# A change to a kernel

A Trainium2 kernel in raw Bass. Each change is traced through the code before it is run; then its result is given, and at the end why.

## The kernel

This version passes the check below. Parts that the changes do not touch are left out, as marked.

~~~python
from contextlib import ExitStack
import concourse.bass as bass
from concourse import mybir
F32 = mybir.dt.float32
F32R = mybir.dt.float32r
BF16 = mybir.dt.bfloat16
I32 = mybir.dt.int32
U32 = mybir.dt.uint32
ALU = mybir.AluOpType
ACT = mybir.ActivationFunctionType
AX = mybir.AxisListType
P = 128
# ... lines 13 to 19 left out
THRESHOLD_BITS, DIGIT = 30, 2
BASE, TOP = 16512, 229344
EARLY_PAIR, LATE_SPLIT = 8, 8
FIRST_DIRECT = (4, 3, 3, 3, 2, 2, 2, 2)
# ... lines 24 to 31 stand in the diff
    blocks = []
    def block(units, k):
# ... lines 34 to 54 left out
def direct_pieces(n, units, pieces):
    if n < len(FIRST_DIRECT):
        return FIRST_DIRECT[n]
# ... lines 58 to 64 stand in the diff
    passes = len(SPLIT_TERMS) * C
    order, slots = [], {}
    starts = [min(n for n in range(LAST) if UPB * bb in blocks[n][0]) for bb in range(B)]
    ends_at = {v: max(n for n in range(LAST) if v in blocks[n][0]) for v in range(UNITS)}
    def at_slots(base, places, stages):
        for place, steps in zip(places, stages, strict=True):
            slots.setdefault(base + place, []).extend(steps)
# ... lines 72 to 74 left out
                *[[("feat", v, co)] for co in range(C)]]
    def tail(v):
# ... lines 77 to 83 stand in the diff
    def down_ends(v):
        steps = [("down_end", v, half) for half in range(2)]
# ... lines 86 to 89 left out
    first = pre(0)
    for steps in first[:2]:
# ... lines 92 to 96 left out
    for steps in first[2:5]:
        order.extend(steps)
    order += [("txt_bias", co) for co in range(C)]
    for steps in first[5:]:
        order.extend(steps)
    at_slots(0, (0, 0, 1, 2, 2, 3, 3, 4, 5), pre(1))
# ... lines 103 to 108 stand in the diff
        at_slots(before, (20, 21, 22, 23, 24, 24, 25, 26, 26), pre(early))
        at_slots(before, (27, 28, 30, 31, 32, 32, 33, 34, 34), pre(late))
        base, early, late = starts[bb], early - UPB, late - UPB
        at_slots(base, (-1, 0, 1, 3, 4, 5, 6, 7, 9, 9, 10, 11, 13, 11, 12, 14), tail(early))
        at_slots(base, (-1, 1, 2, 3, 6, 7, 8, 8, 12, 12, 14, 15, 16, 15, 16, 17), tail(late))
        for v in ([early - UPB, late - UPB] if bb > 1 else []):
            at_slots(base, (3, 5), probs_of(v))
    base = ends_at[va] + 1
# ... lines 117 to 122 stand in the diff
            v, m = UPB * (bb - 1) + i // M, i % M
            n = begin + int(step * i)
# ... lines 125 to 127 left out
    def add(n):
# ... lines 129 to 141 left out
    def fill(n=1):
        for _ in range(n):
            if filler:
                order.extend(filler.pop(0))
    def late_ffn(v):
        steps = []
# ... lines 148 to 155 left out
    def split(name, ex, h):
        return [("split_hi", name, ex, h), ("split_lo", name, ex, h)]
    end = tail(vb)
    end[7] = [("y_guess", vb), ("y_newton_last", vb)]
    ended = []
    def fill_chain(n):
        for _ in range(n):
# ... lines 163 to 202 stand in the diff
        order += up(0, m)
    for ex in range(E):
        for m in range(M):
# ... lines 206 to 210 left out
            if m < M - 1:
                order.append(("e_down", ex, m))
            else:
# ... lines 214 to 252 stand in the diff
    B, S, D = x.shape
    T = ctx_rows.shape[1]
    E, _, H = W1.shape
    C = D // P
    M = H // P
    TOK = BANK
    J = TOK // P
    UPB = S // TOK
    UNITS = B * UPB
    NTOK = B * S
    NT = NTOK // P
    CAP = max(MIN_CAP, int(CAP_FACTOR * NTOK / E))
    A = CAP // P
    G = 4
    I = -(-T // G)
    R = G * I
    ZB, XB, UR = 4, 6, 4
    WIDTH = UPB * TOK
    JT = P // E
    NH = NT // JT
    HC = 4
    NL = 3
    CANDIDATES = (1 << DIGIT) - 1
    assert D % P == 0 and CAP == TOK and I <= 32 and NT % JT == 0 and NH == 2 and UNITS % 2 == 0 and P % E == 0
    with ExitStack() as ctx:
        cursor = [BASE]
        def sb(name, shape, dt=F32, at=None):
            n = 1
            for k in shape[1:]:
                n *= k
            where = cursor[0] if at is None else at
            if at is None:
                cursor[0] += -(-n * (2 if dt == BF16 else 4) // 32) * 32
            return nc.alloc_sbuf_tensor_at(name, shape, dt, offset=where)
        gate_sb = sb("gate_sb", [P, C, E])
        gate_cols = sb("gate_cols", [P, C, 32])
        bs2_rep = sb("bs2_rep", [P, D])
# ... lines 290 to 294 left out
        ident = sb("ident", [P, P])
        ones = sb("ones", [P, P])
# ... lines 297 to 299 left out
        fold = sb("fold", [P, 32])
        iota_slot = sb("iota_slot", [P, P])
        iota_a = sb("iota_a", [P, A])
        tok_part = sb("tok_part", [P, 2])
        tok_tile = sb("tok_tile", [P, NT])
# ... lines 305 to 315 left out
        scale = sb("scale", [P, 2, J])
# ... lines 317 to 322 left out
        probs = sb("probs", [P, NT, E])
        pt = sb("pt", [P, NH * P])
        eq = sb("eq", [P, NH * P])
        gt = sb("gt", [P, NH * P])
        scan = sb("scan", [P, 2, NH * P])
# ... lines 328 to 330 left out
        candidate = sb("candidate", [P, CANDIDATES], I32)
        steps_of = sb("steps_of", [P, THRESHOLD_BITS // DIGIT, CANDIDATES], I32)
        turns_of = sb("turns_of", [P, THRESHOLD_BITS // DIGIT, CANDIDATES], I32)
# ... lines 334 to 339 stand in the diff
        z = sb("z", [P, ZB, G * C * TOK])
        feat = sb("feat", [P, 2, C, WIDTH])
# ... lines 342 to 356 left out
        x_at = cursor[0]
        x_ring = sb("x_ring", [P, XB, J, D])
        u = sb("u", [P, UR, TOK])
        assert cursor[0] <= TOP, cursor[0]
        cursor[0] = first
        w1_s = [sb("w1_s0", [P, 2, C, H], F32R)]
# ... lines 363 to 374 stand in the diff
        slot_a = sb("slot_a", [P, NT, E])
# ... lines 376 to 383 stand in the diff
        w2_s.append(sb("w2_s1", [P, 2, M, D], F32R, at=ws1_at + 2 * C * H * 4))
        unit_bytes = J * D * 4
# ... lines 386 to 392 stand in the diff
        row = setup[:, 2560:2560 + 3 * B * R].rearrange("p (v b r) -> p v b r", v=3, b=B)
        mask_i = setup[:, 2560 + 3 * B * R:2560 + 3 * B * R + B * T].bitcast(I32)
# ... lines 395 to 398 left out
        va, vb = UNITS - 2, UNITS - 1
# ... lines 400 to 402 left out
        SUM = {0: (4, 5), 1: (0, 1)}
        out_rows = out.rearrange("b s d -> (b s) d")
        passes = len(SPLIT_TERMS) * C
        blocks = tanh_blocks(B, UPB, C, T, G)
# ... lines 407 to 413 stand in the diff
            "rho_out": lambda v: RHO[v % 2], "att_shift": lambda v: MISC[0], "y_turned": lambda v, c: MISC[c],
            "logits_out": lambda v: MISC[0], "logits_shift": lambda v: MISC[1], "gelu": lambda v, m: UP[m % 2],
            "down_end": lambda v, half: DOWN[half], "probs_out": lambda hf: MISC[hf], "decide": lambda bit: TOTAL,
# ... lines 417 to 423 stand in the diff
            if kind in BY_DMA:
                continue
# ... lines 426 to 432 left out
        def done(*step):
            name, n = at[step]
            return done_sem[name], n
        def signal(*step):
            return done_sem[at[step][0]]
        def semaphore(name):
            return ctx.enter_context(nc.semaphore(name))
        bank_empty = [done_sem[f"bank{i}_empty"] for i in range(8)]
        loaded = {name: semaphore(f"ld_{name}") for name in
                  ["w", "ctx", "ws", "b1", "bs1", "b", "Wcw", "Wcb", "w_col", "mask", "bcw", "bcb", "gate", "bs2",
                   "ws1", "ws2", "b2", *(f"x{v}" for v in range(UNITS)),
                   *(f"{name}_{ex}" for name in ("w1", "w2") for ex in range(E))]}
        xn2_stored = [semaphore(f"xn2_stored{v}") for v in range(UNITS)]
        stored = [semaphore(f"stored{v}") for v in range(UNITS)]
# ... lines 447 to 453 stand in the diff
                       ("b", b.rearrange("a (c p) -> (a c) p", p=P)),
                       ("Wcw", Wcw.rearrange("a (c p) -> (a c) p", p=P)),
# ... lines 456 to 466 left out
        def feat_of(units, c):
            first = units[0] % UPB * TOK
# ... lines 469 to 476 stand in the diff
        @block.sync
        def _(e):
            e.dma_start(x_ring[:, 0], x_rows(0)).then_inc(loaded["x0"], 16)
            e.dma_start(w_sb[:], W.rearrange("(c p) d -> p c d", p=P)).then_inc(loaded["w"], 16)
            e.dma_start(ctx_sb, ctx_rows.rearrange("b t d -> t b d")).then_inc(loaded["ctx"], 16)
            e.dma_start(ws_sb[:], Ws.rearrange("(c p) d -> p c d", p=P)).then_inc(loaded["ws"], 16)
            for name, src in vec_sources:
                e.dma_start(vec_rows[col[name]:col[name] + src.shape[0], :], src).then_inc(loaded[name], 16)
            e.dma_start(mask_i, ctx_mask.rearrange("b t -> (b t)").partition_broadcast(P)).then_inc(loaded["mask"], 16)
            e.dma_start(bc[:, 0:1], bcw.partition_broadcast(P)).then_inc(loaded["bcw"], 16)
            e.dma_start(bc[:, 1:2], bcb.partition_broadcast(P)).then_inc(loaded["bcb"], 16)
            e.dma_start(gate_sb[:], gate.rearrange("(c p) e -> p c e", p=P)).then_inc(loaded["gate"], 16)
            e.dma_start(bs2_rep[:], bs2.partition_broadcast(P)).then_inc(loaded["bs2"], 16)
# ... lines 490 to 495 stand in the diff
                kind, args = step[0], step[1:]
                if kind == "store_xn2":
# ... lines 498 to 501 left out
                elif kind == "store_out":
# ... lines 503 to 506 left out
                    e.dma_start(rows.rearrange("(j p) d -> p j d", p=P), x_ring[:, v % XB]).then_inc(stored[v], 16)
                elif kind == "load_x":
                    v, = args
                    e.wait_ge(stored[v - XB], 16)
                    e.dma_start(x_ring[:, v % XB], x_rows(v)).then_inc(loaded[f"x{v}"], 16)
# ... lines 512 to 535 stand in the diff
            sums, begun = {}, set()
            left = {(v, r): sum(p[0] == r for units, _, pieces in blocks if v in units for p in pieces)
# ... lines 538 to 547 left out
            for step in order:
# ... lines 549 to 655 left out
                elif kind == "down":
                    v, m, first, end = args
# ... lines 658 to 671 left out
                elif kind == "total":
                    bit, = args
# ... lines 674 to 700 left out
                elif kind == "fold":
                    ex, = args
                    e.wait_ge(*done("listed", ex))
                    e.matmul(take(SLOTS)[:, 0:V * A], picked[:], fold[:, 0:V * A], start=True,
                             stop=True).then_inc(signal(*step), 1)
                elif kind == "g_turn":
                    ex, c = args
                    e.wait_ge(gathered[ex % 2], 16 * A * (ex // 2 + 1))
                    turn_four(take(MISC[c]), xg[:, ex % 2], c).then_inc(signal(*step), 1)
                elif kind == "e_up":
                    ex, m = args
                    k = ex % 2
# ... lines 713 to 720 stand in the diff
                            ins = e.matmul(dst[:], w1_s[k][:, i, c, m * P:(m + 1) * P], xg_s[:, k, j, c, :],
                                           start=c == 0 and n == 0, stop=c == C - 1 and n == 2)
                    ins.then_inc(signal(*step), 1)
                elif kind in ("e_down", "e_sum"):
                    ex, n = args
# ... lines 726 to 733 stand in the diff
                            sums_of = [take(bank) for bank in SUM[k]]
                        else:
# ... lines 736 to 742 stand in the diff
                        part = sums_of[a // 2][:, a % 2 * D:(a % 2 + 1) * D]
# ... lines 744 to 748 left out
        def _(e):
            for step in order:
                kind, args = step[0], step[1:]
                if kind == "tanh":
# ... lines 753 to 755 left out
                    whole = len(pieces) - direct_pieces(n, units, pieces)
# ... lines 757 to 767 left out
                    part = z[:, n % ZB, 0:whole * width]
# ... lines 769 to 796 left out
                elif kind == "split_hi":
                    name, ex, h = args
                    raw, parts = halves(name, ex, h)
# ... lines 800 to 835 left out
                elif kind == "e_out":
# ... lines 837 to 842 left out
                    e.activation(y[:, ex % 2, a, :], bank[:, a % 2 * D:(a % 2 + 1) * D], ACT.Identity,
                                 scale=score[:, ex % NL, a:a + 1]).then_inc(signal(*step), 1)
        @block.gpsimd
        def _(e):
            linked = 0
            def link(ins):
                nonlocal linked
                linked += 1
                ins.then_inc(pool_link, 1)
            e.memset(ident[:], 0.0).then_inc(consts, 1)
            e.wait_ge(consts, 1)
            e.affine_select(out=ident[:], in_=ident[:], compare_op=ALU.not_equal, fill=1.0, base=0, pattern=[[-1, P]],
                            channel_multiplier=1).then_inc(consts, 1)
            e.memset(ones[:], 1.0).then_inc(consts, 1)
            e.memset(spare[:], 0.0).then_inc(consts, 1)
# ... lines 858 to 863 stand in the diff
                   allow_small_or_imprecise_dtypes=True).then_inc(consts, 1)
            e.iota(tok_part[:], [[0, 2]], base=0, channel_multiplier=1,
                   allow_small_or_imprecise_dtypes=True).then_inc(consts, 1)
            e.iota(tok_tile[:], [[1, NT]], base=0, channel_multiplier=0,
                   allow_small_or_imprecise_dtypes=True).then_inc(consts, 1)
            for step in order:
                kind, args = step[0], step[1:]
                if kind in ("x_newton", "y_newton"):
                    v, = args
                    if kind == "x_newton":
                        ve, ry, ra = x_ve, x_ry[:, v], x_ra
                        e.wait_ge(*done("x_guess", v))
                    else:
                        ve, ry, ra = y_ve, y_ry[:, v % 2], y_ra
# ... lines 878 to 895 left out
                elif kind == "earlier":
# ... lines 897 to 900 left out
                    for place in range(THRESHOLD_BITS // DIGIT):
                        for i in range(CANDIDATES):
                            e.memset(steps_of[:, place, i:i + 1], (i + 1) << (place * DIGIT))
# ... lines 904 to 943 stand in the diff
                            e.wait_ge(xn2_stored[v], 16)
                    elif ex > 1:
                        e.wait_ge(*done("g_turn", ex - 2, C - 1))
                    for a in range(A):
                        where = bass.IndirectOffsetOnAxis(idx[:, ex % NL, a:a + 1].bitcast(U32), 0)
                        e.indirect_dma_start(xg[:, ex % 2, a, :], None, xn2_dram[:, :], where).then_inc(gathered[ex % 2], 16)
                elif kind == "scatter":
                    ex, = args
                    if ex == 0:
                        for v in range(UNITS):
                            e.wait_ge(stored[v], 16)
                    else:
                        e.wait_ge(scattered, 16 * A * ex)
                    for a in range(A):
                        where = bass.IndirectOffsetOnAxis(idx[:, ex % NL, a:a + 1].bitcast(U32), 0)
# ... lines 959 to 963 left out
        def _(e):
            linked = 0
            def link(ins):
                nonlocal linked
                linked += 1
                ins.then_inc(vector_link, 1)
# ... lines 970 to 977 left out
            for step in order:
# ... lines 979 to 1156 left out
                elif kind == "y_newton_last":
                    v, = args
                    ve, ry, ra = y_ve, y_ry[:, v % 2], y_ra
                    e.wait_ge(*done("y_guess", v))
# ... lines 1161 to 1171 stand in the diff
                    v, = args
                    e.wait_ge(*done("y_newton" if v < vb else "y_newton_last", v))
                    if v > 1:
                        e.wait_ge(*done("y_turn", v - 2, C - 1))
# ... lines 1176 to 1190 stand in the diff
                    e.wait_ge(*done("y_turn", v, c))
                    if v >= 2:
                        e.wait_ge(*done("logits", v - 2))
                        e.wait_ge(*done(*final["up", v - 2, M - 1]))
# ... lines 1195 to 1212 left out
                elif kind == "router":
# ... lines 1214 to 1217 left out
                    e.wait_ge(vector_link, linked)
                    link(e.reciprocal(inverse, total))
                    e.wait_ge(vector_link, linked)
                    e.tensor_tensor(probs[:, v * J:(v + 1) * J, :], lg[:, v], inverse.unsqueeze(2).broadcast_to([P, J, E]),
                                    ALU.mult).then_inc(signal(*step), 1)
# ... lines 1223 to 1229 stand in the diff
                                                     scalar=shift[:, v, j:j + 1], in1=xs, op0=ALU.add, op1=ALU.add)
                    ins.then_inc(signal(*step), 1)
                elif kind == "probs_out":
                    hf, = args
                    e.wait_ge(*done("probs_turn", hf))
                    e.tensor_copy(pt[:, hf * P:(hf + 1) * P], banks[MISC[hf]][:, 0:P]).then_inc(signal(*step), 1)
                elif kind == "count":
                    bit, = args
                    if bit == THRESHOLD_BITS - DIGIT:
# ... lines 1239 to 1248 stand in the diff
                    bit, = args
                    e.wait_ge(*done("total", bit))
                    e.scalar_tensor_tensor(out=reached[:], in0=tot_ps[:, 0:CANDIDATES], scalar=float(CAP),
                                           in1=turns_of[:, bit // DIGIT, :], op0=ALU.is_ge, op1=ALU.mult).then_inc(signal(*step), 1)
                    e.wait_ge(*done("decide", bit))
                    e.tensor_tensor(digit[:], reached[:, 0:1], reached[:, 1:2], ALU.bitwise_xor)
                    link(e.tensor_tensor(cur[:], reached[:, 2:3], cur[:], ALU.bitwise_xor))
                    e.wait_ge(vector_link, linked)
                    link(e.tensor_tensor(cur[:], digit[:], cur[:], ALU.bitwise_xor))
                    e.wait_ge(vector_link, linked)
# ... lines 1259 to 1268 stand in the diff
                        part = slice(hf * P, (hf + 1) * P)
                        ins = e.tensor_tensor_scan(scan[:, 1, part], eq[:, part], eq[:, part], 0.0, ALU.add, ALU.bypass)
# ... lines 1271 to 1274 left out
                elif kind == "ranked":
# ... lines 1276 to 1278 left out
                    for hf in range(NH):
                        part = slice(hf * P, (hf + 1) * P)
# ... lines 1281 to 1285 left out
                elif kind == "slots":
# ... lines 1287 to 1294 left out
                    e.wait_ge(vector_link, linked)
                    link(e.tensor_copy(slot_c[:].rearrange("p t e -> p (t e)"), eq[:].bitcast(I32)))
                    link(e.tensor_copy(slot_a[:].rearrange("p t e -> p (t e)"), gt[:].bitcast(I32)))
# ... lines 1298 to 1307 stand in the diff
                    e.tensor_tensor(pick[:, :, 0:V * A].rearrange("p t (v a) -> p t v a", v=V),
                                    in_tile[:].unsqueeze(2).broadcast_to([P, NT, V, A]),
                                    vals[:, :, ex, :].unsqueeze(3).broadcast_to([P, NT, V, A]),
                                    ALU.mult).then_inc(signal(*step), 1)
                elif kind == "mark_slots":
                    ex, q = args
                    tiles = slice(q * NT // 4, (q + 1) * NT // 4)
# ... lines 1315 to 1338 left out
                elif kind == "g_lo":
# ... lines 1340 to 1342 left out
                    e.tensor_tensor(xg_s[:, ex % 2, 1, c, :], banks[MISC[c]][:], hi.bitcast(F32),
                                    ALU.subtract).then_inc(signal(*step), 1)
                elif kind == "e_lo":
                    ex, m = args
# ... lines 1347 to 1352 stand in the diff
                    raw, parts = halves(name, ex, h)
                    e.wait_ge(*done("split_hi", name, ex, h))
                    e.tensor_tensor(parts[1], raw, parts[0].bitcast(F32), ALU.subtract).then_inc(signal(*step), 1)
# ... lines 1356 to 1358 left out
def kernel(**inputs):
# ... lines 1360 to 1364 left out
    arrays, args = {}, []
    for name in _INS:
        a = _np.ascontiguousarray(inputs[name])
        arrays[f"in_{name}_dram"] = a
        args.append(nc.dram_tensor(f"in_{name}_dram", a.shape, _mybir.dt.from_np(a.dtype), kind="ExternalInput").ap())
    shape = tuple(inputs['x'].shape)
    out = nc.dram_tensor("out_0_dram", shape, _mybir.dt.float32, kind="ExternalOutput").ap()
    xn2 = nc.dram_tensor("xn2_dram", (shape[0] * shape[1], shape[2]), _mybir.dt.float32, kind="Internal").ap()
# ... lines 1373 to 1375 left out
~~~

## The check

Each version is built for the chip and then run in the instruction-level simulator with its race detector on. The run must end, and the outputs must be finite and agree with the reference within bounds. A version can fail by a data race, a semaphore race, a deadlock, NaN or inf, wrong values, a read of memory that it has not written, or a refusal by the build. The simulator fills memory that was never written with NaN and refuses most reads of bytes that still belong to an earlier tile. The race detector takes semaphore waits and drains, with what follows from them, as order. Queue order serves between TensorE's matmuls and transposes, except in the row-tile case below; on another engine it does not order a compute instruction's write after an earlier compute instruction's read, whatever the distance. It also counts as data races, when nothing orders them, two engines on one PSUM bank and 32-partition quadrant, reads included; two matmuls from different row tiles of one tiling mode into one bank and quadrant; and two Pool instructions in which different Q7 cores both read or both write the same 16 partitions, the cores being counted from each operand's start partition. A wait on an engine's compute instruction covers its earlier compute instructions. Most reads of SBUF or PSUM bytes last written under another tensor's name are refused, padding included.

## Change 1, to the kernel above

~~~diff
--- before.py
+++ after.py
@@ -24,8 +24,9 @@
 AHEAD = 3
 LAG = 2
 BY_VECTOR = ("down_end", "store_out", "load_x")
-B2_ROWS = 33
-LIST_FILL = (2, 3)
+B2_ROWS, B2_LOW = 64, 32
+LIST_FILL = 2
+PIECES = (4, 2)
 SPLIT_TERMS = ((1, 0), (0, 1), (0, 0))
 def tanh_blocks(B, UPB, C, T, G):
     rows = -(-T // G)
@@ -58,7 +59,7 @@
     if len(units) > 1:
         return 1 if n % 3 == 0 and len(pieces) > 2 else 0
     return 1
-def work_order(blocks, B, UPB, C, M, J, E, A, XB, NH):
+def work_order(blocks, B, UPB, C, M, J, E, A, XB, NH, NT):
     UNITS = B * UPB
     LAST = len(blocks)
     va, vb = UNITS - 2, UNITS - 1
@@ -77,7 +78,7 @@
         return [[("rho_out", v)], [("rho_turn", v)], [("att_shift", v)], [("att_exp", v)], [("weigh", v, 0)],
                 [("weigh", v, 1), ("gate_in", v)], [("gates", v)], [("y_guess", v), ("y_newton", v)],
                 [("y_norm", v), ("store_xn2", v)], [("y_turn", v, c) for c in range(C)],
-                *[[("y_turned", v, c)] for c in range(C)], [("whole", v)], [("logits", v)],
+                *[[("y_turned", v, c)] for c in range(C)], [("whole", v, j) for j in range(J)], [("logits", v)],
                 [("logits_out", v), ("logits_turn", v)], [("logits_shift", v)]]
     def probs_of(v):
         return [[("logits_exp", v)], [("router", v)]]
@@ -103,6 +104,7 @@
     at_slots(0, (4, 5, 5, 6, 7), [[("wide",)], [("wide_project", i) for i in range(2)], [("wide_out", 0), ("wide_out", 1)],
                                   [("reps",)], [("router_consts",), ("earlier",)]])
     at_slots(0, (9, 11), [[("split_ws1", c)] for c in range(C)])
+    at_slots(0, (8,), [[("split_b2",)]])
     for bb in range(1, B):
         early, late = UPB * bb, UPB * bb + 1
         before = starts[bb - 1]
@@ -117,6 +119,7 @@
     at_slots(base, (-1, 0, 1, 2, 3, 4, 5, 6, 8, 8, 9, 10, 10, 10, 11, 11), tail(va))
     for v in (va - 2, va - 1):
         at_slots(base, (2, 5), probs_of(v))
+    at_slots(base, (5,), [[("values", 0, NT - 2 * J)]])
     for bb in range(1, B):
         begin, step = (starts[bb] + 15, 2.0) if bb + 1 < B else (starts[bb] + 14, 1.6)
         for i in range(2 * M):
@@ -163,40 +166,68 @@
             steps = filler.pop(0)
             ended.extend(step for step in steps if step[0] in BY_VECTOR)
             order.extend(step for step in steps if step[0] not in BY_VECTOR)
-    order += [*end[0], *end[1], *end[2], ("att_exp", vb), ("logits_exp", va)]
+    order += [*end[0], *end[1], ("load_w1", 0), ("load_w2", 0), *end[2], ("att_exp", vb), ("logits_exp", va)]
     fill_chain(1)
     order += [*end[4], *end[5], *end[6], *end[7]]
     fill_chain(3)
-    order += [("exp_again",), *end[8], *end[9], *ended]
+    first_split = [("split_hi", name, 0, h) for name in ("w1", "w2") for h in range(PIECES[0])]
+    beside = [[("split_lo", *step[1:])] for step in first_split] + [[step] for step in end[12]]
+    order += [("exp_again",), *end[8], *end[9], *first_split, *ended]
     fill(1)
-    order += [*end[10], *end[11], *end[13], *end[12], ("router", va)]
+    order += [*end[10], *end[11], *end[13], ("router", va)]
     fill(1)
-    order += [*end[14], *end[15], ("logits_exp", vb), ("router", vb)]
-    order += [("values",), ("load_w1", 0), ("load_w2", 0)]
-    order += [step for name in ("w1", "w2") for h in range(2) for step in split(name, 0, h)]
-    order += [("load_w1", 1), ("load_w2", 1), ("b2_rows",), ("load_b2",), ("split_b2",)]
+    order += [*end[14], *end[15], ("logits_exp", vb), ("router", vb), ("values", NT - 2 * J, NT)]
     for hf in range(NH):
         order += [("probs_turn", hf), ("probs_out", hf)]
+    order += [("load_w1", 1), ("load_w2", 1)]
     for bit in range(THRESHOLD_BITS - DIGIT, -1, -DIGIT):
         order += [("count", bit), ("total", bit)]
         fill(2)
-        order.append(("decide", bit))
+        order += [*(beside.pop(0) if beside else []), ("decide", bit)]
     order += [("masks",), ("ranks",), ("rank_total",)]
     fill(2)
     order += [("offsets",), ("ranked",)]
     order.append(("slots_turn",))
     fill()
     order.append(("slots",))
-    for ex in range(2):
-        order.append(("mark", ex))
-        fill(LIST_FILL[ex])
-        for q in range(4):
-            order += [("mark_slots", ex, q), ("list", ex, q)]
-        order += [("listed", ex), ("fold", ex), ("folded", ex), ("gather", ex)]
+    order.append(("mark", 0))
+    fill(LIST_FILL)
+    for q in range(4):
+        order += [("mark_slots", 0, q), ("list", 0, q)]
+    order += [("listed", 0), ("fold", 0), ("folded", 0), ("gather", 0), ("mark", 1), ("mark_slots", 1, 0), ("mark_slots", 1, 1)]
     def turn_gathered(ex):
         return [step for c in range(C) for step in (("g_turn", ex, c), ("g_hi", ex, c), ("g_lo", ex, c))]
     def up(ex, m):
         return [("e_up", ex, m), ("e_gelu", ex, m), ("e_hi", ex, m), ("e_lo", ex, m)]
+    def listing(ex, *parts):
+        steps = []
+        for part in parts:
+            if part == "fold":
+                steps += [("fold", ex), ("folded", ex), ("gather", ex)]
+            elif part == "list":
+                steps += [*(("list", ex, q) for q in range(4)), ("listed", ex)]
+            elif part == "mark":
+                steps.append(("mark", ex))
+            else:
+                steps.append(("mark_slots", ex, part))
+        return steps if ex < E else []
+    def beside_experts(ex, m):
+        steps, after = [], ex + 1 < E
+        at_split = {0: ("w1", 0), 1: ("w1", 1), 4: ("w2", 0), 5: ("w2", 1)}
+        if ex == 0:
+            if m < 3:
+                steps += listing(1, *((2,), (3, "list"), ("fold",))[m])
+            elif m < 7:
+                steps += listing(2, *(("mark", 0), (1, 2), (3, "list"), ("fold",))[m - 3])
+        elif m < 6:
+            steps += listing(ex + 2, *(("mark",), (0,), (1,), (2, 3), ("list",), ("fold",))[m])
+        if after and m in at_split:
+            steps += split(at_split[m][0], ex + 1, at_split[m][1])
+        if m == (5 if ex == 0 else 2) and after:
+            steps += turn_gathered(ex + 1)
+        if ex + 2 < E and m in (1, 5):
+            steps.append(("load_w1" if m == 1 else "load_w2", ex + 2))
+        return steps
     fill(len(filler))
     order += turn_gathered(0)
     for m in range(LAG):
@@ -214,39 +245,7 @@
                 for half in range(A // 2):
                     order += [("e_sum", ex, half), ("e_out", ex, 2 * half), ("e_out", ex, 2 * half + 1)]
                 order.append(("scatter", ex))
-            after, next_but_one = ex + 1 < E, ex + 2 < E
-            if m == 0:
-                if after:
-                    order += split("w1", ex + 1, 0)
-                if next_but_one:
-                    order.append(("mark", ex + 2))
-            elif m == 1:
-                if after:
-                    order += split("w1", ex + 1, 1)
-                if next_but_one:
-                    order += [("load_w1", ex + 2), ("mark_slots", ex + 2, 0)]
-            elif m == 2:
-                if next_but_one:
-                    order.append(("mark_slots", ex + 2, 1))
-                if after:
-                    order += turn_gathered(ex + 1)
-            elif m == 3:
-                if next_but_one:
-                    order += [("mark_slots", ex + 2, 2), ("mark_slots", ex + 2, 3)]
-            elif m == 4:
-                if next_but_one:
-                    order += [("list", ex + 2, q) for q in range(4)]
-                if after:
-                    order += split("w2", ex + 1, 0)
-                if next_but_one:
-                    order.append(("listed", ex + 2))
-            elif m == 5:
-                if next_but_one:
-                    order.append(("fold", ex + 2))
-                if after:
-                    order += split("w2", ex + 1, 1)
-                if next_but_one:
-                    order += [("load_w2", ex + 2), ("folded", ex + 2), ("gather", ex + 2)]
+            order += beside_experts(ex, m)
     return order
 def xattn_moe_kernel(nc, x, ctx_rows, ctx_mask, Ws, W, w, b, Wcw, bcw, Wcb, bcb,
                      gate, W1, b1, W2, b2, Ws1, bs1, Ws2, bs2, out, xn2_dram):
@@ -334,6 +333,13 @@
         cnt = sb("cnt", [P, CANDIDATES])
         off = sb("off", [P, 4])
         picked = sb("picked", [P, P])
+        V = 5
+        pick = sb("pick", [P, NT, 32], BF16)
+        vals = sb("vals", [P, NT, E, V], BF16)
+        rest = scan[:, 1, :].rearrange("p (t e) -> p t e", e=E)
+        b2_raw = eq[0:B2_ROWS, :]
+        b2_s = sb("b2_s", [B2_ROWS, D], F32R)
+        b2_row = sb("b2_row", [B2_ROWS, E], F32R)
         idx = sb("idx", [P, NL, A], I32)
         score = sb("score", [P, NL, A])
         first = cursor[0]
@@ -363,12 +369,8 @@
         w2_s = [sb("w2_s0", [P, 2, M, D], F32R)]
         w1_raw = sb("w1_raw", [P, C, H])
         w2_raw = sb("w2_raw", [P, M, D])
-        V = 5
         onehot = sb("onehot", [P, NT, P], BF16)
-        pick = sb("pick", [P, NT, 32], BF16)
         in_tile = sb("in_tile", [P, NT, A], BF16)
-        vals = sb("vals", [P, NT, E, V], BF16)
-        rest = sb("rest", [P, NT, E])
         found = sb("found", [P, V, A])
         slot_i = sb("slot_i", [P, NT * E], I32)
         slot_c = sb("slot_c", [P, NT, E], BF16)
@@ -376,8 +378,6 @@
         hid = sb("hid", [P, HC, TOK])
         hid_s = sb("hid_s", [P, HC, 2, TOK], F32R)
         y = sb("y", [P, 2, A, D])
-        b2_s = sb("b2_s", [B2_ROWS, E * D], F32R)
-        one_rows = sb("one_rows", [B2_ROWS, P], F32R)
         assert cursor[0] <= early_end, (cursor[0], early_end)
         xg_s = sb("xg_s", [P, 2, 2, C, TOK], F32R, at=tr_at)
         w1_s.append(sb("w1_s1", [P, 2, C, H], F32R, at=ws1_at))
@@ -386,7 +386,6 @@
         assert ws1_at + 2 * (C * H + M * D) * 4 <= x_at + 2 * unit_bytes
         assert [v % XB for v in (UNITS - 2, UNITS - 1)] == [0, 1]
         xg = sb("xg", [P, 2, A, D], at=x_at + 2 * unit_bytes)
-        b2_raw = sb("b2_raw", [B2_ROWS, E * D], at=x_at + 4 * unit_bytes)
         ctx_sb = setup[0:T, 0:B * D].rearrange("p (b d) -> p b d", b=B)
         txt_t = setup[:, B * D:B * D + C * B * T].rearrange("p (c n) -> p c n", c=C)
         wide = setup[:, 2048:2048 + 2 * C * P].rearrange("p (v c m) -> p v c m", v=2, c=C)
@@ -407,7 +406,7 @@
         LAST = len(blocks)
         batch_end = [max(n for n in range(LAST) if blocks[n][0][0] // UPB == bb) for bb in range(B)]
         unit_end = [max(n for n in range(LAST) if v in blocks[n][0]) for v in range(UNITS)]
-        order = work_order(blocks, B, UPB, C, M, J, E, A, XB, NH)
+        order = work_order(blocks, B, UPB, C, M, J, E, A, XB, NH, NT)
         EMPTIES = {
             "vec_out": lambda: UP[0], "txt_t": lambda c: DOWN[c], "txt_bias": lambda co: UP[co],
             "wide_out": lambda i: DOWN[i], "x_turned": lambda v, c: MISC[c], "feat": lambda v, co: MISC[co],
@@ -417,7 +416,7 @@
             "offsets": lambda: TOTAL, "slots": lambda: MISC[0], "listed": lambda ex: LIST,
             "folded": lambda ex: SLOTS, "g_lo": lambda ex, c: MISC[c], "e_gelu": lambda ex, m: UP[m % 2],
         }
-        BY_DMA = ("load_x", "load_w1", "load_w2", "load_b2", "store_xn2", "store_out", "gather", "scatter")
+        BY_DMA = ("load_x", "load_w1", "load_w2", "store_xn2", "store_out", "gather", "scatter")
         count, at = {}, {}
         for step in order:
             kind, args = step[0], step[1:]
@@ -445,9 +444,10 @@
         xn2_stored = [semaphore(f"xn2_stored{v}") for v in range(UNITS)]
         stored = [semaphore(f"stored{v}") for v in range(UNITS)]
         gathered = [semaphore(f"gathered{k}") for k in range(2)]
+        first_gathered = [semaphore(f"first_gathered{a}") for a in range(A)]
         scattered = semaphore("scattered")
         consts = semaphore("consts")
-        CONSTS = 11
+        CONSTS, B2_CLEAR = 13, 8
         vector_link, pool_link = semaphore("vector_link"), semaphore("pool_link")
         vec_sources = [("b1", b1.rearrange("e (m p) -> (e m) p", p=P)),
                        ("bs1", bs1.rearrange("(m p) -> m p", p=P)),
@@ -469,8 +469,10 @@
             return feat[:, units[0] // UPB % 2, c, first:first + len(units) * TOK]
         def halves(name, ex, h):
             raw, parts = (w1_raw, w1_s[ex % 2]) if name == "w1" else (w2_raw, w2_s[ex % 2])
-            n = raw.shape[1] // 2
-            return raw[:, h * n:(h + 1) * n], [parts[:, i, h * n:(h + 1) * n] for i in range(2)]
+            n = C * H // PIECES[ex > 0]
+            part = slice(h * n, (h + 1) * n)
+            return (raw[:].rearrange("p a b -> p (a b)")[:, part],
+                    [parts[:, i].rearrange("p a b -> p (a b)")[:, part] for i in range(2)])
         def down_of(ex, m):
             return ("e_down", ex, m) if m < M - 1 else ("e_sum", ex, A // 2 - 1)
         block = ctx.enter_context(nc.Block())
@@ -490,6 +492,9 @@
             e.dma_start(x_ring[:, 1], x_rows(1)).then_inc(loaded["x1"], 16)
             e.dma_start(ws1_raw, Ws1.rearrange("(c p) h -> p c h", p=P)).then_inc(loaded["ws1"], 16)
             e.dma_start(ws2_sb[:], Ws2.rearrange("(m p) d -> p m d", p=P)).then_inc(loaded["ws2"], 16)
+            e.wait_ge(consts, B2_CLEAR)
+            for first in (0, B2_LOW):
+                e.dma_start(b2_raw[first:first + E, :], b2).then_inc(loaded["b2"], 16)
             for v in range(2, XB):
                 e.dma_start(x_ring[:, v], x_rows(v)).then_inc(loaded[f"x{v}"], 16)
             for step in order:
@@ -512,24 +517,16 @@
                 elif kind == "load_w1":
                     ex, = args
                     if ex == 0:
-                        e.wait_ge(*done("router", vb))
                         e.wait_ge(*done("tanh", LAST - 1))
                         e.wait_ge(*done("rho", LAST - 1))
-                        e.wait_ge(*done("y_turned", vb, C - 1))
-                        e.wait_ge(xn2_stored[vb], 16)
                     else:
-                        e.wait_ge(*done("split_lo", "w1", ex - 1, 1))
+                        e.wait_ge(*done("split_lo", "w1", ex - 1, PIECES[ex > 1] - 1))
                     e.dma_start(w1_raw[:], W1[ex].rearrange("(c p) h -> p c h", p=P)).then_inc(loaded[f"w1_{ex}"], 16)
                 elif kind == "load_w2":
                     ex, = args
                     if ex > 0:
-                        e.wait_ge(*done("split_lo", "w2", ex - 1, 1))
+                        e.wait_ge(*done("split_lo", "w2", ex - 1, PIECES[ex > 1] - 1))
                     e.dma_start(w2_raw[:], W2[ex].rearrange("(m p) d -> p m d", p=P)).then_inc(loaded[f"w2_{ex}"], 16)
-                elif kind == "load_b2":
-                    e.wait_ge(*done("b2_rows"))
-                    for row_of in (0, B2_ROWS - 1):
-                        e.dma_start(b2_raw[row_of:row_of + 1, :],
-                                    b2.rearrange("e d -> (e d)").unsqueeze(0)).then_inc(loaded["b2"], 16)
         @block.tensor
         def _(e):
             used = [0] * 8
@@ -705,7 +702,11 @@
                              stop=True).then_inc(signal(*step), 1)
                 elif kind == "g_turn":
                     ex, c = args
-                    e.wait_ge(gathered[ex % 2], 16 * A * (ex // 2 + 1))
+                    if ex:
+                        e.wait_ge(gathered[ex % 2], 16 * A * (ex // 2 + ex % 2))
+                    else:
+                        for a in range(A):
+                            e.wait_ge(first_gathered[a], 16)
                     turn_four(take(MISC[c]), xg[:, ex % 2], c).then_inc(signal(*step), 1)
                 elif kind == "e_up":
                     ex, m = args
@@ -713,8 +714,7 @@
                     if m == 0:
                         e.wait_ge(*done("g_lo", ex, 0))
                         e.wait_ge(*done("g_lo", ex, C - 1))
-                        e.wait_ge(*done("split_lo", "w1", ex, 0))
-                        e.wait_ge(*done("split_lo", "w1", ex, 1))
+                        e.wait_ge(*done("split_lo", "w1", ex, PIECES[ex > 0] - 1))
                     dst = take(UP[m % 2])
                     for c in range(C):
                         for n, (i, j) in enumerate(SPLIT_TERMS):
@@ -726,8 +726,7 @@
                     m = n if kind == "e_down" else M - 1
                     k, h = ex % 2, m % HC
                     if m == 0:
-                        e.wait_ge(*done("split_lo", "w2", ex, 0))
-                        e.wait_ge(*done("split_lo", "w2", ex, 1))
+                        e.wait_ge(*done("split_lo", "w2", ex, PIECES[ex > 0] - 1))
                         if ex == 0:
                             e.wait_ge(*done("split_b2"))
                         if ex < 2:
@@ -736,7 +735,7 @@
                             e.wait_ge(*done("e_out", ex - 2, A - 1))
                             sums_of = [banks[bank] for bank in SUM[k]]
                         for a in range(A):
-                            e.matmul(sums_of[a // 2][:, a % 2 * D:(a % 2 + 1) * D], one_rows[:], b2_s[:, ex * D:(ex + 1) * D],
+                            e.matmul(sums_of[a // 2][:, a % 2 * D:(a % 2 + 1) * D], b2_row[:, ex:ex + 1].broadcast_to([B2_ROWS, P]), b2_s[:],
                                      start=a % 2 == 0, stop=False, skip_group_check=True)
                     e.wait_ge(*done("e_lo", ex, m))
                     for a in range(A) if kind == "e_down" else (2 * n, 2 * n + 1):
@@ -858,6 +857,8 @@
             e.memset(row, 0.0).then_inc(consts, 1)
             e.memset(window[:], 0.0).then_inc(consts, 1)
             e.memset(gate_cols[:], 0.0).then_inc(consts, 1)
+            e.memset(b2_raw, 0.0).then_inc(consts, 1)
+            e.memset(pick[:], 0.0).then_inc(consts, 1)
             e.iota(iota_slot[:], [[1, P]], base=0, channel_multiplier=0,
                    allow_small_or_imprecise_dtypes=True).then_inc(consts, 1)
             e.iota(iota_a[:], [[1, A]], base=0, channel_multiplier=0,
@@ -904,40 +905,27 @@
                             ins = e.memset(turns_of[:, place, i:i + 1], (i + 1 ^ i) << (place * DIGIT))
                     ins.then_inc(signal(*step), 1)
                 elif kind == "values":
-                    e.wait_ge(*done("router", vb))
-                    e.wait_ge(*done("tanh", LAST - 1))
-                    e.wait_ge(*done("rho", LAST - 1))
-                    e.wait_ge(*done("y_turned", vb, C - 1))
-                    e.wait_ge(xn2_stored[vb], 16)
-                    e.memset(pick[:], 0.0)
-                    e.wait_ge(consts, CONSTS)
-                    e.tensor_copy(vals[:, :, :, 0], tok_tile[:].unsqueeze(2).broadcast_to([P, NT, E]))
-                    e.tensor_copy(vals[:, :, :, 1], tok_part[:, 0:1].unsqueeze(2).broadcast_to([P, NT, E]))
-                    link(e.tensor_copy(vals[:, :, :, 2], probs[:]))
+                    first, end = args
+                    tiles = slice(first, end)
+                    shape = [P, end - first, E]
+                    if first == 0:
+                        e.wait_ge(consts, CONSTS)
+                    e.tensor_copy(vals[:, tiles, :, 0], tok_tile[:, tiles].unsqueeze(2).broadcast_to(shape))
+                    e.tensor_copy(vals[:, tiles, :, 1], tok_part[:, 0:1].unsqueeze(2).broadcast_to(shape))
+                    e.wait_ge(*done("router", end // J - 1))
+                    link(e.tensor_copy(vals[:, tiles, :, 2], probs[:, tiles, :]))
                     e.wait_ge(pool_link, linked)
-                    link(e.tensor_tensor(rest[:], probs[:], vals[:, :, :, 2], ALU.subtract))
+                    link(e.tensor_tensor(rest[:, tiles, :], probs[:, tiles, :], vals[:, tiles, :, 2], ALU.subtract))
                     e.wait_ge(pool_link, linked)
-                    link(e.tensor_copy(vals[:, :, :, 3], rest[:]))
+                    link(e.tensor_copy(vals[:, tiles, :, 3], rest[:, tiles, :]))
                     e.wait_ge(pool_link, linked)
-                    e.tensor_tensor(vals[:, :, :, 4], rest[:], vals[:, :, :, 3],
-                                    ALU.subtract).then_inc(signal(*step), 1)
-                elif kind == "b2_rows":
-                    e.wait_ge(stored[4], 16)
-                    e.wait_ge(stored[5], 16)
-                    e.memset(b2_raw[:], 0.0).then_inc(signal(*step), 1)
-                elif kind == "split_b2":
-                    last_row = slice(B2_ROWS - 1, B2_ROWS)
-                    e.tensor_copy(one_rows[:], ones[0:B2_ROWS, :])
-                    e.wait_ge(loaded["b2"], 32)
-                    link(e.tensor_copy(b2_s[:], b2_raw[:]))
-                    e.wait_ge(pool_link, linked)
-                    e.tensor_tensor(b2_s[last_row, :], b2_raw[last_row, :], b2_s[last_row, :].bitcast(F32),
+                    e.tensor_tensor(vals[:, tiles, :, 4], rest[:, tiles, :], vals[:, tiles, :, 3],
                                     ALU.subtract).then_inc(signal(*step), 1)
                 elif kind == "gather":
                     ex, = args
                     e.wait_ge(*done("folded", ex))
                     if ex == 0:
-                        e.wait_ge(*done("split_b2"))
+                        e.wait_ge(*done("values", NT - 2 * J, NT))
                         e.wait_ge(stored[2], 16)
                         e.wait_ge(stored[3], 16)
                         for v in range(UNITS):
@@ -946,7 +934,8 @@
                         e.wait_ge(*done("g_turn", ex - 2, C - 1))
                     for a in range(A):
                         where = bass.IndirectOffsetOnAxis(idx[:, ex % NL, a:a + 1].bitcast(U32), 0)
-                        e.indirect_dma_start(xg[:, ex % 2, a, :], None, xn2_dram[:, :], where).then_inc(gathered[ex % 2], 16)
+                        e.indirect_dma_start(xg[:, ex % 2, a, :], None, xn2_dram[:, :],
+                                             where).then_inc(gathered[ex % 2] if ex else first_gathered[a], 16)
                 elif kind == "scatter":
                     ex, = args
                     if ex == 0:
@@ -1161,11 +1150,9 @@
                     for i in range(3):
                         link(e.tensor_tensor(ra[:], ry, ry, ALU.mult))
                         e.wait_ge(vector_link, linked)
-                        link(e.tensor_tensor(ra[:], ra[:], ve[:], ALU.mult))
+                        link(e.scalar_tensor_tensor(out=ra[:], in0=ra[:], scalar=-0.5, in1=ve[:], op0=ALU.mult, op1=ALU.mult))
                         e.wait_ge(vector_link, linked)
-                        link(e.tensor_scalar(ra[:], ra[:], -0.5, 1.5, ALU.mult, ALU.add))
-                        e.wait_ge(vector_link, linked)
-                        link(e.tensor_tensor(ry, ra[:], ry, ALU.mult))
+                        link(e.scalar_tensor_tensor(out=ry, in0=ra[:], scalar=1.5, in1=ry, op0=ALU.add, op1=ALU.mult))
                         e.wait_ge(vector_link, linked)
                     e.tensor_tensor(ry, ry, scale[:, v % 2], ALU.mult).then_inc(signal(*step), 1)
                 elif kind == "y_norm":
@@ -1176,15 +1163,13 @@
                         e.wait_ge(xn2_stored[v - 2], 16)
                     normalise(x_ring[:, v % XB], xn2[:, v % 2], x_mv[:, v, :, 0], y_ry[:, v % 2]).then_inc(signal(*step), 1)
                 elif kind == "whole":
-                    v, = args
-                    xs = x_ring[:, v % XB]
+                    v, j = args
+                    row_of = x_ring[:, v % XB, j, :]
                     if v == 0:
                         e.wait_ge(loaded["bs2"], 16)
                     e.wait_ge(*done("y_norm", v))
-                    for j in range(J):
-                        ins = e.scalar_tensor_tensor(out=xs[:, j, :], in0=xs[:, j, :], scalar=scale[:, v % 2, j:j + 1],
-                                                     in1=bs2_rep[:], op0=ALU.mult, op1=ALU.add)
-                    ins.then_inc(signal(*step), 1)
+                    e.scalar_tensor_tensor(out=row_of, in0=row_of, scalar=scale[:, v % 2, j:j + 1], in1=bs2_rep[:],
+                                           op0=ALU.mult, op1=ALU.add).then_inc(signal(*step), 1)
                 elif kind == "y_turned":
                     v, c = args
                     src, hi = banks[MISC[c]], tr[:, v % 2, 0, c, :]
@@ -1223,7 +1208,7 @@
                 elif kind == "down_end":
                     v, half = args
                     e.wait_ge(*done(*final["down", v, M - 1]))
-                    e.wait_ge(*done("whole", v))
+                    e.wait_ge(*done("whole", v, J - 1))
                     for j in (2 * half, 2 * half + 1):
                         xs = x_ring[:, v % XB, j, :]
                         ins = e.scalar_tensor_tensor(out=xs, in0=banks[DOWN[half]][:, j % 2 * D:(j % 2 + 1) * D],
@@ -1239,10 +1224,12 @@
                         e.wait_ge(*done("probs_out", 0))
                         e.wait_ge(*done("probs_out", NH - 1))
                         e.wait_ge(*done("earlier"))
-                        link(e.tensor_copy(candidate[:], steps_of[:, bit // DIGIT, :]))
-                    e.wait_ge(vector_link, linked)
+                        asked = steps_of[:, bit // DIGIT, :]
+                    else:
+                        e.wait_ge(vector_link, candidates_at)
+                        asked = candidate[:]
                     for i, passed in enumerate((gt[:], eq[:], scan[:, 0, :])):
-                        ins = e.tensor_scalar(passed, pt[:], candidate[:, i:i + 1].bitcast(F32), None, ALU.is_ge, ALU.add,
+                        ins = e.tensor_scalar(passed, pt[:], asked[:, i:i + 1].bitcast(F32), None, ALU.is_ge, ALU.add,
                                               accum_out=cnt[:, i:i + 1])
                     ins.then_inc(signal(*step), 1)
                 elif kind == "decide":
@@ -1259,10 +1246,12 @@
                     if bit:
                         link(e.tensor_tensor(candidate[:], steps_of[:, bit // DIGIT - 1, :], cur[:].broadcast_to([P, CANDIDATES]),
                                              ALU.bitwise_or))
+                        candidates_at = linked
                 elif kind == "masks":
                     e.tensor_scalar(gt[:], pt[:], cur[:, 0:1].bitcast(F32), None, ALU.is_gt)
                     link(e.tensor_scalar(eq[:], pt[:], cur[:, 0:1].bitcast(F32), None, ALU.is_equal))
                 elif kind == "ranks":
+                    e.wait_ge(*done("values", NT - 2 * J, NT))
                     e.wait_ge(vector_link, linked)
                     e.tensor_tensor_scan(scan[:, 0, :], gt[:], gt[:], 0.0, ALU.add, ALU.bypass)
                     for hf in range(NH):
@@ -1298,10 +1287,13 @@
                     e.wait_ge(vector_link, linked)
                 elif kind == "mark":
                     ex, = args
+                    if ex == 1:
+                        e.wait_ge(first_gathered[1], 16)
                     link(e.tensor_tensor(in_tile[:], slot_a[:, :, ex:ex + 1].broadcast_to([P, NT, A]),
                                          iota_a[:].unsqueeze(1).broadcast_to([P, NT, A]), ALU.is_equal))
                     if ex == 0:
-                        e.wait_ge(*done("values"))
+                        e.wait_ge(*done("values", 0, NT - 2 * J))
+                        e.wait_ge(*done("values", NT - 2 * J, NT))
                     else:
                         e.wait_ge(*done("list", ex - 1, 3))
                     e.wait_ge(vector_link, linked)
@@ -1347,6 +1339,14 @@
                     h = m % HC
                     e.wait_ge(*done("e_hi", ex, m))
                     e.tensor_tensor(hid_s[:, h, 1, :], hid[:, h, :], hid_s[:, h, 0, :].bitcast(F32),
+                                    ALU.subtract).then_inc(signal(*step), 1)
+                elif kind == "split_b2":
+                    low = slice(B2_LOW, B2_ROWS)
+                    e.wait_ge(loaded["b2"], 32)
+                    e.tensor_tensor(b2_row[:], ident[0:B2_ROWS, 0:E], ident[0:B2_ROWS, B2_LOW:B2_LOW + E], ALU.add)
+                    link(e.tensor_copy(b2_s[:], b2_raw))
+                    e.wait_ge(vector_link, linked)
+                    e.tensor_tensor(b2_s[low, :], b2_raw[low, :], b2_s[low, :].bitcast(F32),
                                     ALU.subtract).then_inc(signal(*step), 1)
                 elif kind == "split_lo":
                     name, ex, h = args
~~~

### Trace

1. Hunks in order.
- Constants: `B2_ROWS, B2_LOW = 64, 32`, scalar `LIST_FILL`, `PIECES = (4, 2)`.
- `work_order`: `whole` per j; `split_b2` at slot 8; `values` in two parts; earlier `load_w1`/`load_w2`; expert-0 splits moved; `beside` pieces; new listing order.
- Allocation: `pick`, `vals`, `b2_s`, `b2_row` go before `first`; `rest` aliases `scan[:, 1]`; `b2_raw` aliases `eq`; `one_rows` goes.
- Semaphores: `first_gathered`, `CONSTS` 13, `B2_CLEAR` 8.
- `halves` flattened; sync loads b2 early and drops waits before `load_w1` 0.
- Tensor: new `g_turn` counts, split waits, bias matmul.
- Pool: two memsets, `values` by tiles, gather semaphores.
- Vector: shorter Newton, `whole`, `count` operands, `ranks` wait, `mark` wait, `split_b2`.

2. Sizes. `G * C * TOK` with `a % 2 * D` in a 512-word bank suggests D=256, C=2. The `eq` width NH*P=256 must be D for the b2 load and NT*E for `rest`: NT=32, E=8, J=4, UNITS=8, A=4. The listing uses m=6, so M=8, H=1024 fits. Shared growth is 2048+2560+1024+32=5664 bytes. The total to `TOP` cannot be formed from printed lines. The expert region loses more than 13 KiB, so `early_end` gains room.

3. Does `consts` 8 mean `b2_raw` is clear? Counting: ident 1, affine 2, ones 3, spare 4, row 5, window 6, gate_cols 7, b2_raw 8, pick 9, iota_slot 10, iota_a 11, tok_part 12, tok_tile 13. Both constants agree. Sync waits before writing rows 0..7 and 32..39. Pool needs nothing from sync for these memsets in the printed lines.

4. Is the b2 sum right? `b2_row[k, e]` is 1 at k=e and k=32+e. `b2_s` holds the rounded rows, then rows 32..63 become raw minus rounded. For ex=3, rows 3 and 35 contribute high plus remainder; all others are zero times zero. Every row 0..63 has been memset, so no NaN enters. The two vector inputs start at partition 0 in the first op and at 32 in the last, one quadrant each, so the hang rule in the Trainium skill's page VectorE: DVE Perf Modes does not arise. Lhs is [64, 128] with step 0, rhs [64, 256]: K=64, M=128, N=256. The skill names no refusal of a zero step in the stationary operand; the operand is SBUF, its partitions come from dim 0.

5. When is `eq` overwritten? The first `count` does that on Vector. `split_b2` reads it on Vector much earlier, and `e.wait_ge(*done("probs_out", NH - 1))` waits on a later Vector instruction, covering those reads. The DMAs were waited by `loaded["b2"], 32`, both together. Ident reaches Vector through consts 8, sync, and that load. No race.

6. May `load_w1` 0 start without router, y_turned and xn2 waits? From `first`: w1_s0 16384 bytes, w2_s0 to 32768, w1_raw to 40960, w2_raw to 49152. `z` starts at `first` and has 4*4096*4=65536 bytes. All four lie inside z. Its writers and readers end with `tanh` LAST-1 and `rho` LAST-1, both waited. ACT's `split_hi` follows the load. Onehot ends at 57344, also in z. `hid` crosses into feat, but its write follows e_up, g_lo and gather 0, which waits for every xn2 store and for `values`; Vector is far past feat by then. The removed waits are not needed for the bytes now written early.

7. Splits in pieces: C*H/4=512 elements, h=0..3 covers 2048; M*D is 2048 too. e_up 0 waits piece 3, ex 1 waits piece 1. `load_w1` 1 waits `PIECES[False]-1`=3 of expert 0; `load_w1` 2 waits piece 1 of expert 1. Right. Sync meets `load_w1` 1 and `load_w2` 1 before the bit loop and blocks at the first until `split_lo` w1,0,3 at bit iteration 3, and at the second until `split_lo` w2,0,3 at bit iteration 7. Could Vector need sync meanwhile? Expert-0 splits need only loads issued earlier; store_xn2 of vb also precedes. Nothing printed waits on a blocked store before then.

8. Does `beside` drain? 8 low pieces plus 4 `whole` steps make 12 against 15 iterations. `whole` vb,3 arrives at iteration 11. A `down_end` vb ahead of it on Vector would hang. By then 4+2+24=30 filler entries have gone. The filler construction is left out; the retained `LIST_FILL` and `fill(len(filler))` fit a list that lasts beyond 36 entries, with vb's end last. This stays a residual risk.

9. `whole` j writes x rows after `done("y_norm", v)`; `down_end` waits j=3, covering 0..2. Scale for vb has no later writer among units.

10. `values` 0..24 waits router 24//4-1=5, placed at the same slot just before it; 24..32 waits router 7. Each subtraction follows a `pool_link` wait. `rest` is scan half 1; count uses only half 0, and `ranks` waits for the second part before touching half 1. `pick` columns 20..31 are zeroed at consts 9, before `mark` can pass its Pool waits.

11. Count: bit 28 reads `steps_of`, after `earlier`. Bit 26 waits `candidates_at`, the link of decide 28's OR; bit 0 likewise from decide 2. That wait covers the prior count's writes of gt, eq and scan. `candidate` is rewritten only after decide's own wait following count. Initial candidate copy is unnecessary.

12. Newton: (ra*-0.5)*ve, then (ra+1.5)*ry equals the former product, with a wait after each link.

13. Gather counts: ex 0 uses four private semaphores at 16. ex 1 waits gathered[1] 64; ex 2 gathered[0] 64; ex 3 128; ex 4 128; ex 7: 3+1=4, 256. All match. `mark` 1 waits first_gathered[1]; gather 0 precedes in order and depends on stores 2, 3 and on xn2 stores, none needing `mark` 1. xg covers slots 2 and 3, both waited.

14. Listing: ex 1 fold at ex 0 m=2, turned at m=5; e_up 1,0 enters at m=6 with LAG 2. ex 2 fold at m=6, turned at ex 1 m=2. ex 3 fold at ex 1 m=5, turned at ex 2 m=2. Idx ring of three: the reuse waits of `folded` are left out. `mark_slots` 1 precedes no needed list of expert 0.

15. Weighing: no fault was found in printed lines. The riskiest new access is the early weight DMA over z, closed by `e.wait_ge(*done("rho", LAST - 1))` together with the tanh wait. The remaining doubts are total space, the filler length against `whole` of vb, and the zero-step stationary operand. The forecast is a pass.

Verdict before the run: it passes the check (chance of passing: 77 in 100).

### Result

The version passed the check.

## Why change 1 passed

A near version failed with a semaphore race:

~~~text
SemaphoreRace: DVE (I-9496) waits for semaphore $226 gathered0 >= 32, which can be met by Pool (I-7086) (incremented it to 16), Pool (I-7089) (incremented it to 32) and also by Pool (I-7092) (incremented it to 48), Pool (I-7095) (incremented it to 64): on hardware the wait may pass after either.
~~~

From that version to this one:

~~~diff
--- before.py
+++ after.py
@@ -445,4 +445,5 @@
         stored = [semaphore(f"stored{v}") for v in range(UNITS)]
         gathered = [semaphore(f"gathered{k}") for k in range(2)]
+        first_gathered = [semaphore(f"first_gathered{a}") for a in range(A)]
         scattered = semaphore("scattered")
         consts = semaphore("consts")
@@ -702,5 +703,9 @@
                 elif kind == "g_turn":
                     ex, c = args
-                    e.wait_ge(gathered[ex % 2], 16 * A * (ex // 2 + 1))
+                    if ex:
+                        e.wait_ge(gathered[ex % 2], 16 * A * (ex // 2 + ex % 2))
+                    else:
+                        for a in range(A):
+                            e.wait_ge(first_gathered[a], 16)
                     turn_four(take(MISC[c]), xg[:, ex % 2], c).then_inc(signal(*step), 1)
                 elif kind == "e_up":
@@ -930,5 +935,6 @@
                     for a in range(A):
                         where = bass.IndirectOffsetOnAxis(idx[:, ex % NL, a:a + 1].bitcast(U32), 0)
-                        e.indirect_dma_start(xg[:, ex % 2, a, :], None, xn2_dram[:, :], where).then_inc(gathered[ex % 2], 16)
+                        e.indirect_dma_start(xg[:, ex % 2, a, :], None, xn2_dram[:, :],
+                                             where).then_inc(gathered[ex % 2] if ex else first_gathered[a], 16)
                 elif kind == "scatter":
                     ex, = args
@@ -1283,5 +1289,5 @@
                     ex, = args
                     if ex == 1:
-                        e.wait_ge(gathered[0], 16 * 2)
+                        e.wait_ge(first_gathered[1], 16)
                     link(e.tensor_tensor(in_tile[:], slot_a[:, :, ex:ex + 1].broadcast_to([P, NT, A]),
                                          iota_a[:].unsqueeze(1).broadcast_to([P, NT, A]), ALU.is_equal))
~~~

The easiest place to break is the new wait of `mark` 1, which asks for the second of four gathers into `xg` and not for all of them. In the near version all four of expert 0's gathers increment `gathered[0]` by 16, and the wait is `e.wait_ge(gathered[0], 16 * 2)`. The message names DVE I-9496 waiting for 32, while Pool I-7086, I-7089, I-7092 and I-7095 take the count to 16, 32, 48 and 64. The first two can meet 32, but so can others. The DMA page of the Trainium skill gives the ground: DMAs finish independently and an intermediate value does not tell which data landed, so a wait for only some of several DMAs in flight with no order among them needs a semaphore that the others do not increment.

This version gives each gather its own: `gathered[ex % 2] if ex else first_gathered[a]`. `mark` 1 waits for `first_gathered[1]` at 16, which only gather a=1 can supply. `g_turn` 0 waits for all four at 16. Since expert 0 no longer counts on `gathered[0]`, the other totals become `16 * A * (ex // 2 + ex % 2)`: 64 for experts 1 and 2, 128 for 3 and 4, 256 for 7. Each is the full sum issued so far on its semaphore, so no partial count is asked for.

On a chip. No chip run of this version is shown, and a pass in the simulator leaves that open.

The trace in hindsight. The forecast was right. Step 13 decided it: it found the four private semaphores and recounted the totals correctly. It did not ask what a wait for a partial count on a shared semaphore would do, which is the risk the near run shows. Step 4 is false in "all others are zero times zero": for expert 3 the other 14 b2 rows (7 high, 7 remainder) are multiplied by a zero weight but are not themselves all zero; only the 48 remaining rows are zero on both sides. The sum is unchanged. The pass settles the doubts on space, on the filler's length in step 8 and on the builder taking the zero-step operand. Steps 8 and 14 rested partly on left-out lines, and the sizes in step 2 were inferred.

To carry over. When a wait is added for some of several DMAs in flight, check that the awaited count can come only from those DMAs; if others add to the same semaphore and their increments are ordered neither after the wait nor after the awaited ones, give each its own and recount every later total on the old one.
